# A change to a kernel

A Trainium2 kernel in Tile for eight cores. Each change is traced through the code before it is run; then its result is given, and at the end why.

## The inputs

From the reference program:

~~~python
kernel_name = 'mk_vit_tower_d1_tok_img256_2c0ea5'
~~~

The reference program's inputs, by name, type and shape, before any split over the cores:

~~~text
x: bfloat16 [4, 64, 512, 64]
L0_tok_W: bfloat16 [256, 1152]
L0_attn_W_qkv: bfloat16 [256, 768]
L0_attn_b_qkv: bfloat16 [768]
L0_attn_W_out: bfloat16 [256, 256]
L0_attn_b_out: bfloat16 [256]
L0_ffn_router_w: bfloat16 [8, 256]
L0_ffn_w1: bfloat16 [8, 256, 256]
L0_ffn_b1: bfloat16 [8, 256]
L0_ffn_w2: bfloat16 [8, 256, 256]
L0_ffn_b2: bfloat16 [8, 256]
~~~

## The kernel

This version passes the check below.

~~~python
from contextlib import ExitStack
import ml_dtypes
import numpy as np
import concourse.bass as bass
import concourse.tile as tile
from concourse import mybir
from concourse.libnrt import PhysicalAddress, logical_to_physical_core_id
from concourse.replica_groups import get_dma_mask_from_physical
BF = mybir.dt.bfloat16
F32 = mybir.dt.float32
ACT = mybir.ActivationFunctionType
ALU = mybir.AluOpType
AX = mybir.AxisListType
PS = bass.MemoryType.PSUM
GROUPS = [list(range(8))]
SHIFT = 1.0 / 16.0
ROWS = [
    (("R", 0), ("R", 8)), (("R", 2), ("R", 6)), (("R", 4), ("I", 4)), (("I", 2), ("I", 6)),
    (("R", 1), ("R", 7)), (("R", 3), ("R", 5)), (("I", 1), ("I", 7)), (("I", 3), ("I", 5)),
]
def _bf16(v):
    u = np.asarray(v, np.float32).view(np.uint32)
    r = (u + 0x7FFF + ((u >> 16) & 1)) & np.uint32(0xFFFF0000)
    return r.view(np.float32)
def _coef(kind, f, p):
    a = 2.0 * np.pi * ((f * p) % 16) / 16.0
    c = np.cos(a) if kind == "R" else -np.sin(a)
    return 0.0 if abs(c) < 1e-9 else c
def _dft_tables():
    scales = []
    for j in range(8):
        vals = sorted({abs(_coef(k, f, j)) for pr in ROWS for (k, f) in pr} - {0.0})
        s = np.linspace(1.0, 2.0, 20001)
        err = np.zeros_like(s)
        for v in vals:
            err = np.maximum(err, np.abs(_bf16((s * v).astype(np.float32)) / (s * v) - 1))
        scales.append(float(s[int(np.argmin(err))]))
    tab = np.zeros((8, 8, 2), np.float32)
    for j in range(8):
        for kt, pr in enumerate(ROWS):
            for h, (kind, f) in enumerate(pr):
                tab[j, kt, h] = _bf16(np.float32(scales[j] * _coef(kind, f, j)))
    return tab, scales
def _peer(arm, rank):
    node = arm.node_id_4
    logical = arm.logical - arm.logical % 8 + rank
    phys = logical_to_physical_core_id(logical, node, trn_type="TRN2")
    pa = PhysicalAddress.from_phys(phys, node_id=node)
    return pa, get_dma_mask_from_physical(arm.pa.phys, phys)
def _route(arm, src, dst):
    base, node = arm.logical - arm.logical % 8, arm.node_id_4
    a, b = (logical_to_physical_core_id(base + r, node, trn_type="TRN2") for r in (src, dst))
    return get_dma_mask_from_physical(a, b)
def input_shard_spec():
    return {"x": (("core_a", "core_b"), None, None, "hbm")}
def kernel(tc, ins, outs):
    nc = tc.nc
    x = ins["x"]
    out = outs[0]
    V, A, T, G, S = nc.vector, nc.scalar, nc.tensor, nc.gpsimd, nc.sync
    pid = nc.sync.partition_id()
    pid_sa = nc.partition_id(engines=(mybir.EngineType.SP, mybir.EngineType.Activation))
    tab, scales = _dft_tables()
    cst = np.zeros((128, 128 + 64 + 64 + 4), np.float32)
    cst[:, 0:128] = np.eye(128)
    cst[:, 128:192] = np.concatenate([np.eye(64), np.eye(64)], 0)
    for j in range(8):
        for kt in range(8):
            col = 192 + (j // 2) * 16 + kt * 2 + j % 2
            sign = -1.0 if kt >= 4 and j % 2 else 1.0
            cst[0:64, col] = sign * tab[j, kt, 0]
            cst[64:128, col] = sign * tab[j, kt, 1]
    for p in range(36):
        cst[p, 256 + p % 4] = 1.0
    cst_d = nc.inline_tensor(cst.astype(ml_dtypes.bfloat16), name="dftconst")
    mts = np.zeros((4, 128, 16, 64), np.float32)
    for jp in range(4):
        for p in range(128):
            mts[jp, p, :, p % 64] = cst[p, 192 + 16 * jp:192 + 16 * jp + 16]
    mts_d = nc.inline_tensor(mts.reshape(512, 1024).astype(ml_dtypes.bfloat16), name="dftmats")
    with ExitStack() as st:
        const = st.enter_context(tc.tile_pool(name="const", bufs=1))
        big = st.enter_context(tc.tile_pool(name="big", bufs=1))
        small = st.enter_context(tc.tile_pool(name="small", bufs=6))
        dram = st.enter_context(tc.tile_pool(name="dram", bufs=2, space=bass.MemoryType.DRAM))
        hA = big.tile([128, 16, 256], F32, name="hA")
        lnT = big.tile([128, 2, 2048], BF, name="lnT")
        q2T = big.tile([128, 2, 2048], BF, name="q2T")
        w1 = big.tile([128, 8, 2, 256], BF, name="w1")
        w2 = big.tile([128, 8, 2, 256], BF, name="w2")
        qp = st.enter_context(tc.tile_pool(name="qp", bufs=2))
        xst = ExitStack()
        xp = xst.enter_context(tc.tile_pool(name="xp", bufs=1))
        work = xst.enter_context(tc.tile_pool(name="work", bufs=3))
        cb = const.tile([128, 260], BF, name="cb")
        A.dma_start(out=cb[:], in_=cst_d[:, :])
        ident = cb[:, 0:128]
        Wn = const.tile([128, 2, 1152], BF, name="Wn")
        S.dma_start(out=Wn[:], in_=ins["L0_tok_W"][:, :].rearrange("(h p) f -> p h f", p=128))
        XR = [xp.tile([128, 8, 8, 32], BF, name=f"XR{c}") for c in range(4)]
        XA = xp.tile([128, 8, 32, 32], BF, name="XA")
        XB = xp.tile([128, 8, 32, 32], BF, name="XB")
        xr = x[0].rearrange("c (k q p) v -> q c k p v", k=32, q=2, p=8)
        Wqkv = const.tile([128, 2, 768], BF, name="Wqkv")
        Wo = const.tile([128, 2, 256], BF, name="Wo")
        g1 = const.tile([1, 1], F32, name="g1")
        G.memset(g1[:], 0.0)
        A.activation(g1[:], g1[:], ACT.Gelu)
        Ms = [xp.tile([128, 16, 64], BF, name=f"M{jp}") for jp in range(4)]
        for jp in range(2):
            S.dma_start(out=Ms[jp][:].rearrange("p q c -> p (q c)"), in_=mts_d[128 * jp:128 * jp + 128, :])
        boutb = const.tile([128, 256], BF, name="boutb")
        for ch in range(4):
            ks = slice(8 * ch, 8 * ch + 8)
            (A if ch == 0 else S).dma_start(out=XR[ch][64:128], in_=xr[1, :, ks])
            S.dma_start(out=XR[ch][0:64], in_=xr[0, :, ks])
            if ch == 0:
                for jp in range(2, 4):
                    S.dma_start(out=Ms[jp][:].rearrange("p q c -> p (q c)"), in_=mts_d[128 * jp:128 * jp + 128, :])
                S.dma_start(out=Wqkv[:], in_=ins["L0_attn_W_qkv"][:, :].rearrange("(h p) f -> p h f", p=128))
                S.dma_start(out=boutb[:], in_=ins["L0_attn_b_out"][:].partition_broadcast(128))
                S.dma_start(out=Wo[:], in_=ins["L0_attn_W_out"][:, :].rearrange("(h p) f -> p h f", p=128))
        sm = const.tile([38, 128], BF, name="sm")
        bkrow = const.tile([1, 256], BF, name="bkrow")
        xe = const.tile([64, 32], BF, name="xe")
        b2r = const.tile([128, 256], BF, name="b2r")
        S.dma_start(out=w1[:], in_=ins["L0_ffn_w1"][:, :, :].rearrange("e (h p) f -> p e h f", p=128))
        S.dma_start(out=w2[:], in_=ins["L0_ffn_w2"][:, :, :].rearrange("e (h p) f -> p e h f", p=128))
        bkv = const.tile([128, 256], BF, name="bkv")
        E0 = const.tile([128, 128], BF, name="E0")
        V.memset(E0[:], 0.0)
        V.memset(E0[0:1, :], 1.0 / (256.0 * SHIFT))
        onesn = const.tile([128, 128], BF, name="onesn")
        V.memset(onesn[:], -1.0 / 256.0)
        zero = const.tile([128, 128], BF, name="zero")
        G.memset(zero[:], 0.0)
        mhalf = const.tile([128, 4], F32, name="mhalf")
        G.memset(mhalf[:], -0.5)
        G.memset(bkv[:], 0.0)
        ones = const.tile([128, 128], BF, name="ones")
        V.memset(ones[:], 1.0)
        identf = const.tile([128, 128], F32, name="identf")
        revi = const.tile([128, 4, 8], F32, name="revi")
        scp = const.tile([128, 4], F32, name="scp")
        scm = const.tile([128, 4], F32, name="scm")
        for j in range(8):
            hs = slice(64 * (j % 2), 64 * (j % 2) + 64)
            G.memset(scp[hs, j // 2:j // 2 + 1], 1.0 / (4.0 * scales[j]))
            G.memset(scm[hs, j // 2:j // 2 + 1], -1.0 / (4.0 * scales[j]))
        WX = const.tile([128, 8, 256], BF, name="WX")
        Wqc = const.tile([128, 2, 256], BF, name="Wqc")
        WkA = const.tile([128, 2, 256], BF, name="WkA")
        Wvo = const.tile([128, 2, 256], BF, name="Wvo")
        smv = const.tile([128, 2], BF, name="smv")
        bvo = const.tile([128, 256], F32, name="bvo")
        smT = const.tile([128, 38], BF, name="smT")
        b1f = const.tile([128, 16], F32, name="b1f")
        bq1 = const.tile([128, 2], F32, name="bq1")
        b2z = const.tile([128, 4, 256], BF, name="b2z")
        mskf = const.tile([128, 4], F32, name="mskf")
        kvr = const.tile([128, 516], F32, name="kvr")
        KVP = const.tile([128, 2, 258], F32, name="KVP")
        KVb = const.tile([128, 2, 256], BF, name="KVb")
        invn = const.tile([128, 16], F32, name="invn")
        G.memset(KVP[:, :, 257:258], 0.0)
        def piece_even(ch, i):
            ks = slice(8 * ch, 8 * ch + 8)
            xq = XR[ch][:].rearrange("c k p v -> c p k v")
            d, sl = i % 2, i // 2
            src = d ^ sl
            V.tensor_copy(XA[64 * d:64 * d + 64, sl::2, ks, :], xq[64 * src:64 * src + 64, d::2])
        def piece_odd_first(ch, q):
            i, hf = q // 2, q % 2
            ks = slice(8 * ch, 8 * ch + 8)
            xq = XR[ch][:].rearrange("c k p v -> c p k v")
            sl = slice(i + 4 * hf, i + 4 * hf + 3, 2)
            A.activation(XB[64 * i:64 * i + 64, sl, ks, :], xq[64:128, sl], ACT.Copy)
        def piece_odd_second(ch, q):
            i, hf = q // 2, q % 2
            xq = XR[ch][:].rearrange("c k p v -> c p k v")
            d, lo = 1 - i, 1 if ch == 0 else 0
            dst = XB[64 * d:64 * d + 64, i + 4 * hf:i + 4 * hf + 3:2]
            G.tensor_copy(dst[:, :, 8 * ch + lo - 1:8 * ch + 7, :], xq[0:64, d + 4 * hf:d + 4 * hf + 3:2, lo:8, :])
            if ch == 3:
                G.tensor_copy(dst[:, :, 31, :], xe[:].unsqueeze(1).broadcast_to([64, 2, 32]))
        E = mybir.EngineType
        order = ExitStack()
        order.enter_context(tc.manual_schedule(engines={E.PE, E.Activation, E.DVE, E.Pool}))
        msum = const.tile([128, 2, 2], F32, name="msum")
        bm = const.tile([128, 2], F32, name="bm")
        mj = const.tile([128, 256], BF, name="mjunk")
        bks = const.tile([1, 2], F32, name="bks")
        with tc.tile_pool(name="prep", bufs=1) as prep, \
                tc.tile_pool(name="pps", bufs=1, space=PS) as pps:
            warm = pps.tile([128, 512], F32, name="warm")
            for _ in range(9):
                T.matmul(warm[:], lhsT=E0[:], rhs=ones[:].unsqueeze(1).broadcast_to([128, 4, 128]), start=True, stop=True)
            WT = prep.tile([128, 8, 256], BF, name="WT")
            gidx = {("R", f): f for f in range(9)}
            gidx.update({("I", f): 9 + f for f in range(9)})
            Wg = Wn[:].rearrange("p h (g c) -> p h g c", c=64)
            Wp = prep.tile([128, 8, 2, 2, 64], BF, name="Wp")
            G.dma_start(out=sm[0:16, :], in_=ins["L0_ffn_b1"][:, :].rearrange("e (h p) -> (e h) p", p=128))
            G.dma_start(out=sm[16:22, :], in_=ins["L0_attn_b_qkv"][:].rearrange("(a p) -> a p", p=128))
            G.dma_start(out=sm[22:38, :], in_=ins["L0_ffn_router_w"][:, :].rearrange("e (h p) -> (e h) p", p=128))
            G.dma_start(out=bkrow[:], in_=ins["L0_attn_b_qkv"][256:512].unsqueeze(0))
            G.dma_start(out=xe[:], in_=x[0, :, 511, :])
            for kt, (a, b) in enumerate(ROWS):
                ga, gb = gidx[a], gidx[b]
                V.tensor_copy(Wp[:, kt], Wg[:, :, ga:gb + 1:gb - ga, :])
            for k2 in range(4):
                pt = pps.tile([128, 2, 256], BF, name="pt", bufs=3)
                for i in range(2):
                    for h in range(2):
                        T.transpose(pt[:, i, 128 * h:128 * h + 128],
                                    Wp[:, 2 * k2 + i, h].rearrange("p g c -> p (g c)"), ident)
                if k2 % 2 == 0:
                    A.activation(WT[:, 2 * k2:2 * k2 + 2, :], pt[:], ACT.Copy)
                else:
                    V.tensor_copy(WT[:, 2 * k2:2 * k2 + 2, :], pt[:])
            for q in range(2):
                piece_even(0, q)
            pws = []
            for jp in range(4):
                pw = pps.tile([128, 2, 256], F32, name="pw", bufs=4)
                pws.append(pw)
                for par in range(2):
                    use = [kt for kt in range(4 * par, 4 * par + 4) if np.any(tab[2 * jp:2 * jp + 2, kt])]
                    for i, kt in enumerate(use):
                        T.matmul(pw[:, par, :], lhsT=Ms[jp][:, 2 * kt:2 * kt + 2, :].rearrange("p q c -> p (q c)"),
                                 rhs=WT[:, kt, :], start=i == 0, stop=i == len(use) - 1)
            for q in range(4):
                piece_odd_second(0, q)
            piece_odd_first(0, 0)
            piece_odd_first(0, 1)
            for jp in range(4):
                pw = pws[jp]
                if jp < 2:
                    piece_even(0, 2 + jp)
                Es = prep.tile([128, 256], F32, name="Es", bufs=2)
                A.activation(Es[:], pw[:, 0, :], ACT.Identity, scale=scp[:, jp:jp + 1])
                if jp < 2:
                    piece_odd_first(0, 2 + jp)
                if jp == 3:
                    A.activation(mj[0:1, :], bkrow[:], ACT.Copy, scale=1.0 / 256.0, accum_out=bks[:, 0:1])
                    continue
                for sl, sc in enumerate((scp, scm)):
                    V.scalar_tensor_tensor(WX[:, 2 * jp + sl, :], pw[:, 1, :], sc[:, jp:jp + 1], Es[:], ALU.mult, ALU.add)
            for sl, sc in enumerate((scp, scm)):
                V.scalar_tensor_tensor(WX[:, 6 + sl, :], pws[3][:, 1, :], sc[:, 3:4], Es[:], ALU.mult, ALU.add)
            for h in range(2):
                A.activation(mj[:], Wqkv[:, h, 256:512], ACT.Copy, scale=1.0 / 256.0, accum_out=msum[:, h, 1:2])
                V.tensor_scalar(WkA[:, h, :], Wqkv[:, h, 256:512], msum[:, h, 1:2], None, ALU.subtract)
            V.tensor_scalar(bkv[0:1, :], bkrow[:], bks[:, 0:1], None, ALU.subtract)
        kvst = ExitStack()
        kcc = kvst.enter_context(tc.collective(replica_groups=GROUPS, shared_outs=[kvr[:]], sems=1, stream="kv"))
        q4 = {}
        def q_mm(g, c, pq):
            ts = slice(512 * g, 512 * g + 512)
            for h in range(2):
                T.matmul(pq[:], lhsT=Wqc[:, h, 128 * c:128 * c + 128], rhs=lnT[:, h, ts],
                         start=h == 0, stop=h == 1)
        def q_sq(g, c, pq):
            A.activation(q2T[:, c, 512 * g:512 * g + 512], pq[:], ACT.Square, bias=bq1[:, c:c + 1], scale=1024.0)
        def q_4(g, c):
            ts = slice(512 * g, 512 * g + 512)
            q4[g, c] = qp.tile([128, 512], BF, name=f"q4{c}")
            V.tensor_tensor(q4[g, c][:], q2T[:, c, ts], q2T[:, c, ts], ALU.mult)
        def q_sum(g, pn):
            for tt in range(4):
                for c in range(2):
                    T.matmul(pn[:, tt:tt + 1], lhsT=q4[g, c][:, 128 * tt:128 * tt + 128],
                             rhs=ones[:, 0:1], start=c == 0, stop=c == 1)
        qs = {}
        def q_max(g, pn):
            qs[g] = small.tile([128, 4], F32, name="qs")
            V.tensor_scalar(qs[g][:], pn[:, 0:4], (1e-19 * 2.0 ** 20) ** 2, None, ALU.max)
        def q_pow(g):
            G.tensor_tensor(invn[:, 4 * g:4 * g + 4], qs[g][:], mhalf[:], ALU.pow)
        with tc.tile_pool(name="s1ps", bufs=1, space=PS, reuse_waits="tile") as sp:
            psG = [sp.tile([128, 512], F32, name=f"psG{c}") for c in range(2)]
            PH = [sp.tile([128, 512], F32, name=f"PH{i}") for i in range(3)]
            PT = sp.tile([128, 4, 128], BF, name="PT")
            PK = [sp.tile([128, 512], F32, name=f"PK{i}") for i in range(2)]
            mv, lnh, nmr, rstd, k2, k2s, k2p = {}, {}, {}, {}, {}, {}, {}
            def p_trans(t):
                for h in range(2):
                    T.transpose(PT[:, h, :], lnh[t][:, 128 * h:128 * h + 128], ident)
            def p_tok(t, lo=0, hi=8):
                j, o = t // 2, t % 2
                Xs = XA if o == 0 else XB
                for p in range(lo, hi):
                    T.matmul(PH[t % 3][:, 0:256], lhsT=Xs[:, p, 4 * j:4 * j + 4, :], rhs=WX[:, p, :],
                             start=p == 0, stop=p == 7)
            def p_keys(t):
                pk, ts = PK[t % 2], slice(128 * t, 128 * t + 128)
                for h in range(2):
                    T.matmul(pk[:, 0:256], lhsT=lnT[:, h, ts], rhs=WkA[:, h, :], start=h == 0, stop=h == 1)
            def p_gram(t):
                for c in range(2):
                    if t == 0:
                        T.matmul(psG[c][:, 0:384], lhsT=zero[:], rhs=ones[:].unsqueeze(1).broadcast_to([128, 3, 128]),
                                 start=True, stop=False, skip_group_check=True)
                    cs = slice(128 * c, 128 * c + 128)
                    T.matmul(psG[c][:, 0:256], lhsT=lnh[t][:, cs], rhs=k2p[t][:],
                             start=False, stop=t == 15, skip_group_check=True)
                    T.matmul(psG[c][:, 256:384], lhsT=k2p[t][:, cs], rhs=k2p[t][:, cs],
                             start=False, stop=t == 15, skip_group_check=True)
            def a_lnT(t):
                A.activation(lnT[:, :, 128 * t:128 * t + 128], PT[:, 0:2, :], ACT.Copy)
            def a_norm(t):
                lnh[t] = work.tile([128, 256], BF, name="lnh", bufs=5)
                A.activation(lnh[t][:], PH[t % 3][:, 0:256], ACT.Identity, bias=nmr[t][:], scale=rstd[t][:])
            def a_square(t):
                k2[t] = work.tile([128, 256], F32, name="k2")
                k2s[t] = small.tile([128, 1], F32, name="k2s")
                A.activation(k2[t][:], PK[t % 2][:, 0:256], ACT.Square, accum_out=k2s[t][:])
            def v_stats_k2p(t, u):
                if 0 <= t < 16:
                    st6 = small.tile([128, 6], F32, name="st6")
                    mv[t] = small.tile([128, 2], F32, name="mv")
                    V.bn_stats(st6[:], PH[t % 3][:, 0:256])
                if 0 <= u < 16:
                    rk = small.tile([128, 1], F32, name="rk")
                    V.tensor_scalar(k2s[u][:], k2s[u][:], 1e-7, None, ALU.add)
                if 0 <= t < 16:
                    V.bn_aggr(mv[t][:], st6[:])
                if 0 <= u < 16:
                    V.reciprocal(rk[:], k2s[u][:])
                if 0 <= t < 16:
                    V.tensor_scalar(mv[t][:, 1:2], mv[t][:, 1:2], 1e-5, None, ALU.add)
                    V.tensor_scalar(mv[t][:, 0:1], mv[t][:, 0:1], -1.0, None, ALU.mult)
                if 0 <= u < 16:
                    k2p[u] = work.tile([128, 256], BF, name="k2p")
                    V.tensor_scalar(k2p[u][:], k2[u][:], rk[:], None, ALU.mult)
            def v_h(t):
                V.tensor_tensor(hA[:, t, :], PH[t % 3][:, 0:256], boutb[:], ALU.add)
            def g_rstd(t):
                rstd[t] = small.tile([128, 1], F32, name="rstd")
                nmr[t] = small.tile([128, 1], F32, name="nmr")
                G.tensor_tensor(rstd[t][:], mv[t][:, 1:2], mhalf[:, 0:1], ALU.pow)
                G.tensor_scalar(nmr[t][:], mv[t][:, 0:1], rstd[t][:], SHIFT, ALU.mult, ALU.add)
            WvT = work.tile([128, 2, 256], BF, name="WvT", bufs=1)
            def values_weights(i):
                if i == 0:
                    for h in range(2):
                        T.matmul(psG[1][:, 256:512], lhsT=onesn[:], rhs=WkA[:, h, :], start=h == 0, stop=False)
                    T.matmul(psG[1][:, 256:512], lhsT=E0[:], rhs=bkv[:], start=False, stop=True)
                    for h in range(2):
                        V.tensor_tensor(WkA[:, h, :], WkA[:, h, :], psG[1][:, 256:512], ALU.add)
                    for c in range(2):
                        for h in range(2):
                            T.transpose(PT[:, 2 * c + h, :], Wqkv[:, h, 512 + 128 * c:512 + 128 * c + 128], ident)
                    A.activation(WvT[:].rearrange("p c f -> p (c f)"), PT[:].rearrange("p c f -> p (c f)"), ACT.Copy)
                elif i == 1:
                    for h in range(2):
                        for c in range(2):
                            T.matmul(psG[0][:, 256 * h:256 * h + 256], lhsT=WvT[:, c, 128 * h:128 * h + 128], rhs=Wo[:, c, :],
                                     start=c == 0, stop=c == 1)
                    A.activation(Wvo[:], psG[0][:].rearrange("p (h f) -> p h f", h=2), ACT.Copy)
                    T.transpose(PT[:, 0, 0:38], sm[:], cb[0:38, 0:38])
                    A.activation(smT[:], PT[:, 0, 0:38], ACT.Copy)
                    A.activation(smv[:], smT[:, 20:22], ACT.Copy, scale=1.0 / (256.0 * SHIFT))
                else:
                    for c in range(2):
                        T.matmul(psG[1][:, 0:256], lhsT=smv[:, c:c + 1].broadcast_to([128, 128]), rhs=Wo[:, c, :],
                                 start=c == 0, stop=False)
                    for h in range(2):
                        T.matmul(psG[1][:, 0:256], lhsT=onesn[:], rhs=Wvo[:, h, :], start=False, stop=h == 1)
                    T.matmul(psG[1][:, 256:258], lhsT=ones[:], rhs=smT[:, 16:18], start=True, stop=True)
                    A.activation(bvo[:], psG[1][:, 0:256], ACT.Copy)
                    A.activation(bm[:], psG[1][:, 256:258], ACT.Copy, scale=1.0 / 256.0)
                    A.activation(b1f[:], smT[:, 0:16], ACT.Copy)
            def q_shift(ps):
                for c in range(2):
                    for h in range(2):
                        T.matmul(ps[:, c:c + 1], lhsT=Wqc[:, h, 128 * c:128 * c + 128], rhs=ones[:, 0:1], start=h == 0, stop=h == 1)
                V.scalar_tensor_tensor(bq1[:], ps[:, 0:2], -1024.0 * SHIFT, bq1[:], ALU.mult, ALU.add)
            def late_weights(s):
                if s == 11:
                    G.memset(b2r[:], 0.0)
                    G.memset(b2r[32:64, :], 1.0)
                    G.dma_start(out=b2r[0:32, :], in_=ins["L0_ffn_b2"][:, :].unsqueeze(1).broadcast_to([8, 4, 256]))
                    G.tensor_tensor(bm[:, 0:1], bm[:, 0:1], bm[:, 1:2], ALU.add)
                    G.tensor_scalar(bq1[:], smT[:, 16:18], bm[:, 0:1], 1024.0, ALU.subtract, ALU.mult)
                elif s == 12:
                    for h in range(2):
                        A.activation(mj[:], Wqkv[:, h, 0:256], ACT.Copy, scale=1.0 / 256.0, accum_out=msum[:, h, 0:1])
                    for h in range(2):
                        G.tensor_tensor(Wvo[:, h, :], Wvo[:, h, :], bvo[:], ALU.add)
                elif s == 13:
                    for h in range(2):
                        V.tensor_scalar(Wqc[:, h, :], Wqkv[:, h, 0:256], msum[:, h, 0:1], None, ALU.subtract)
                elif s == 14:
                    G.tensor_copy(identf[:], ident)
                    G.tensor_copy(mskf[:], cb[:, 256:260])
                    for e in range(8):
                        G.memset(revi[:, :, e], float(8 - e))
            piece_odd_second(1, 0)
            piece_odd_first(1, 0)
            for s in range(19):
                n1 = s + 1
                t2 = 2 <= s < 18
                if s == 16:
                    q_shift(PK[0])
                if s < 16:
                    p_tok(s, 0, 4)
                if t2:
                    p_trans(s - 2)
                    a_lnT(s - 2)
                if s < 16:
                    p_tok(s, 4, 8)
                else:
                    q_mm((s - 16) // 2 if s < 18 else 1, (s - 16) % 2, PH[(1, 2, 0)[s - 16]])
                if s == 17:
                    q_sq(0, 0, PH[1])
                if 4 <= s < 16:
                    p_gram(s - 4)
                if 1 <= s < 17:
                    a_norm(s - 1)
                if s < 3:
                    values_weights(s)
                if t2:
                    p_keys(s - 2)
                    a_square(s - 2)
                if s == 18:
                    q_sq(0, 1, PH[2])
                    q_sq(1, 0, PH[0])
                if n1 < 12:
                    piece_odd_first(n1 // 4 + 1, n1 % 4)
                v_stats_k2p(s, s - 3)
                if n1 < 12:
                    piece_odd_second(n1 // 4 + 1, n1 % 4)
                if s < 16:
                    g_rstd(s)
                if s == 0:
                    piece_even(1, 0)
                if n1 < 12:
                    piece_even(n1 // 4 + 1, n1 % 4)
                if s < 16:
                    v_h(s)
                if s == 16:
                    p_gram(12)
                if s >= 16:
                    p_gram(s - 3)
                late_weights(s)
                if s == 18:
                    q_4(0, 0)
                    q_4(0, 1)
            junk = [work.tile([128, 128], F32, name=f"junk{c}", bufs=1) for c in range(2)]
            def kv_copy(c):
                A.activation(KVP[:, c, 0:256], psG[c][:, 0:256], ACT.Copy)
            def kv_norm(c):
                V.scalar_tensor_tensor(junk[c][:], psG[c][:, 256:384], 1.0, identf[:], ALU.mult, ALU.mult,
                                       accum_out=KVP[:, c, 256:257])
            kv_copy(0)
            kv_norm(1)
            kv_copy(1)
            kv_norm(0)
            q_sum(0, PK[0])
            q_max(0, PK[0])
            for arm in tc.SwitchCoreId([mybir.EngineType.Pool], n=256):
                pa, mask = _peer(arm, (arm.logical % 8) ^ 1)
                kcc.remote_dma(kvr[:], KVP[:].rearrange("p c f -> p (c f)"), remote_sem=kcc.sems[0],
                               pid=pa.pnc, routing_id=pa.rid, dma_engine_mask=mask)
                kcc.wait_inc(kcc.sems[0], bin(mask).count("1"), acquire=[kvr[:]])
            kvst.close()
            q_mm(1, 1, PH[1])
            q_mm(2, 0, PH[2])
            q_mm(2, 1, PH[0])
            q_sq(1, 1, PH[1])
            q_sq(2, 0, PH[2])
            q_sq(2, 1, PH[0])
            q_4(1, 0)
            q_4(1, 1)
            q_sum(1, PK[1])
            q_max(1, PK[1])
            q_mm(3, 0, PH[1])
            q_mm(3, 1, PH[2])
            q_sq(3, 0, PH[1])
            q_sq(3, 1, PH[2])
            q_4(2, 0)
            q_4(2, 1)
        xst.close()
        late = st.enter_context(tc.tile_pool(name="late", bufs=1))
        stg = late.tile([128, 8, 4096], BF, name="stg")
        xT = lnT
        ov = out[:, :, :].flatten().rearrange("(r v j k x) -> k v r j x", r=8, v=32, j=8, k=4, x=512)
        with tc.tile_pool(name="fps", bufs=1, space=PS, reuse_waits="tile") as sp, \
                tc.tile_pool(name="ffn", bufs=2) as fp, \
                tc.collective(replica_groups=GROUPS, shared_outs=[stg[:]], sems=12, stream="out") as occ:
            state = {}
            PB = sp.tile([128, 2, 256], F32, name="PB")
            PU = [sp.tile([128, 2, 2, 128], BF, name=f"PU{i}") for i in range(2)]
            rs_, s2_, s1_, mv_, cw_, l2_ = {}, {}, {}, {}, {}, {}
            def n_start(g):
                cw_[g] = fp.tile([128, 128], BF, name="cw")
                G.memset(cw_[g][:], 0.0)
                rs_[g] = small.tile([128, 4], F32, name="rs")
                s2_[g] = small.tile([128, 4], F32, name="s2")
                s1_[g] = small.tile([128, 4], F32, name="s1")
            def n_t2(g, tp, bank):
                for i in range(2):
                    t = 4 * g + 2 * tp + i
                    for c in range(2):
                        T.matmul(bank[:, i, :], lhsT=q2T[:, c, 128 * t:128 * t + 128], rhs=KVb[:, c, :],
                                 start=c == 0, stop=c == 1)
            def n_res(g, tp, bank):
                for i in range(2):
                    t = 4 * g + 2 * tp + i
                    V.scalar_tensor_tensor(hA[:, t, :], bank[:, i, :], invn[:, t:t + 1], hA[:, t, :], ALU.mult, ALU.add)
            def n_var(g, tp):
                mvg = mv_[g, tp] = small.tile([128, 2, 2], F32, name="mvg")
                ps = slice(2 * tp, 2 * tp + 2)
                sts = [small.tile([128, 6], F32, name="st6") for _ in range(2)]
                for i in range(2):
                    V.bn_stats(sts[i][:], hA[:, 4 * g + 2 * tp + i, :])
                for i in range(2):
                    V.bn_aggr(mvg[:, i, :], sts[i][:])
                V.tensor_scalar(rs_[g][:, ps], mvg[:, :, 1], 1e-5, None, ALU.add)
            def n_pow(g, tp):
                ps = slice(2 * tp, 2 * tp + 2)
                G.tensor_tensor(rs_[g][:, ps], rs_[g][:, ps], mhalf[:, 0:2], ALU.pow)
            def n_s2(g, tp):
                ps = slice(2 * tp, 2 * tp + 2)
                V.scalar_tensor_tensor(s2_[g][:, ps], mv_[g, tp][:, :, 0], -1.0, rs_[g][:, ps], ALU.mult, ALU.mult)
            def n_l2(g, tp):
                for i in range(2):
                    tt = 2 * tp + i
                    l2 = l2_[g, tt] = fp.tile([128, 256], BF, name="l2", bufs=4)
                    if g >= 2 or g == 0 and i == 0:
                        A.activation(l2[:], hA[:, 4 * g + tt, :], ACT.Identity, bias=s2_[g][:, tt:tt + 1],
                                     scale=rs_[g][:, tt:tt + 1])
                    else:
                        G.tensor_scalar(l2[:], hA[:, 4 * g + tt, :], rs_[g][:, tt:tt + 1], s2_[g][:, tt:tt + 1],
                                        ALU.mult, ALU.add)
            def n_tr(g, tp):
                for i in range(2):
                    for h in range(2):
                        T.transpose(PU[tp][:, h, i, :], l2_[g, 2 * tp + i][:, 128 * h:128 * h + 128], ident)
            def n_xT(g, tp):
                t0 = 512 * g + 256 * tp
                A.activation(xT[:, :, t0:t0 + 256], PU[tp][:].rearrange("p h t k -> p h (t k)"), ACT.Copy)
            def r_logits(g, bank):
                pL = bank[:, 0, 0:32].rearrange("p (t e) -> p t e", t=4)
                rw = smT[:, 22:38].rearrange("p (e h) -> p h e", h=2)
                for tt in range(4):
                    t = 4 * g + tt
                    for h in range(2):
                        T.matmul(pL[:, tt, :], lhsT=xT[:, h, 128 * t:128 * t + 128], rhs=rw[:, h, :], start=h == 0, stop=h == 1)
            sel_, gap_, th_ = {}, {}, {}
            def r_top(g, bank, between=lambda: None):
                pL = bank[:, 0, 0:32].rearrange("p (t e) -> p t e", t=4)
                L = fp.tile([128, 4, 8], F32, name="L")
                V.tensor_copy(L[:], pL)
                sel, mx = [], []
                for i in range(2):
                    m = small.tile([128, 4], F32, name=f"m{i}")
                    V.tensor_reduce(m[:], L[:], AX.X, ALU.max)
                    eq = fp.tile([128, 4, 8], F32, name=f"eq{i}")
                    V.tensor_tensor(eq[:], L[:], m[:].unsqueeze(2).broadcast_to([128, 4, 8]), ALU.is_equal)
                    if i == 1:
                        gap = gap_[g] = small.tile([128, 4], F32, name="gap")
                        V.tensor_tensor(gap[:], mx[0][:], m[:], ALU.subtract)
                    V.tensor_tensor(eq[:], eq[:], revi[:], ALU.mult)
                    r = small.tile([128, 4], F32, name=f"r{i}")
                    V.tensor_reduce(r[:], eq[:], AX.X, ALU.max)
                    V.tensor_tensor(eq[:], revi[:], r[:].unsqueeze(2).broadcast_to([128, 4, 8]), ALU.is_equal)
                    sel.append(eq)
                    mx.append(m)
                    if i == 0:
                        between()
                        V.scalar_tensor_tensor(L[:], eq[:], -3.0e38, L[:], ALU.mult, ALU.add)
                sel_[g] = sel
                V.tensor_scalar(s1_[g][:], rs_[g][:], 1.0, None, ALU.add)
            def r_tanh(g):
                th_[g] = small.tile([128, 4], F32, name="th")
                A.activation(th_[g][:], gap_[g][:], ACT.Tanh, scale=0.5)
            def r_cw(g):
                cw, sel, th = cw_[g], sel_[g], th_[g]
                wt = [small.tile([128, 4], F32, name=f"wt{i}") for i in range(2)]
                V.tensor_scalar(wt[0][:], th[:], 0.5, 0.5, ALU.mult, ALU.add)
                V.tensor_scalar(wt[1][:], th[:], -0.5, 0.5, ALU.mult, ALU.add)
                for i in range(2):
                    V.tensor_tensor(sel[i][:], sel[i][:], wt[i][:].unsqueeze(2).broadcast_to([128, 4, 8]), ALU.mult)
                V.tensor_tensor(cw[:, 0:32].rearrange("p (e t) -> p t e", t=4), sel[0][:], sel[1][:], ALU.add)
                V.tensor_copy(cw[:, 32:36], s2_[g][:])
            def r_cT(g):
                pc = PU[0][:, 0, 0, :]
                T.transpose(pc, cw_[g][:], ident)
                cT = fp.tile([128, 128], BF, name="cT")
                V.tensor_copy(cT[:], pc)
                cd = dram.tile([32, 128], BF, name="cd")
                G.dma_start(out=cd[:, :], in_=cT[0:32, :])
                state[g] = (cT, cd, s1_[g])
            def r_cB(g):
                cT, cd, s1 = state[g]
                cB = fp.tile([128, 8, 512], BF, name="cB")
                G.dma_start(out=cB[:].rearrange("p e t -> p (e t)"),
                            in_=cd[:, :].rearrange("a b -> (a b)").partition_broadcast(128))
                state[g] = (cT, cB, s1)
            def prelim(g):
                n_start(g)
                for tp in range(2):
                    n_t2(g, tp, PB)
                    n_res(g, tp, PB)
                    n_var(g, tp)
                    n_pow(g, tp)
                    n_s2(g, tp)
                    n_l2(g, tp)
                    yield
                for tp in range(2):
                    n_tr(g, tp)
                    n_xT(g, tp)
                    yield
                r_logits(g, PB)
                r_top(g, PB)
                r_tanh(g)
                r_cw(g)
                r_cT(g)
                r_cB(g)
                yield
            hTs = {}
            NH = 14
            def up(g, e, half=None):
                lo, n = (0, 512) if half is None else (256 * half, 256)
                ts = slice(512 * g + lo, 512 * g + lo + n)
                if (g, e) not in hTs:
                    hTs[g, e] = fp.tile([128, 2, 512], BF, name="hT", bufs=NH)
                hT = hTs[g, e]
                for m in range(2):
                    pg = sp.tile([128, 512], F32, name="pg", bufs=3)
                    for h in range(2):
                        T.matmul(pg[:, 0:n], lhsT=w1[:, e, h, 128 * m:128 * m + 128], rhs=xT[:, h, ts], start=h == 0, stop=h == 1)
                    A.activation(hT[:, m, lo:lo + n], pg[:, 0:n], ACT.Gelu, bias=b1f[:, 2 * e + m:2 * e + m + 1])
            def scale(g, e, half=None):
                ts = slice(0, 512) if half is None else slice(256 * half, 256 * half + 256)
                n = ts.stop - ts.start
                hT = hTs[g, e][:, :, ts]
                V.tensor_tensor(hT, hT, state[g][1][:, e, ts].unsqueeze(1).broadcast_to([128, 2, n]), ALU.mult)
            def down(g, tts):
                cT, _, s1 = state[g]
                acc = sp.tile([128, 2, 256], F32, name="acc", bufs=2)
                T.matmul(acc[:, 0:len(tts), :], lhsT=cT[:], rhs=b2z[:, tts[0]:tts[-1] + 1, :],
                         start=True, stop=False, skip_group_check=True)
                for i, tt in enumerate(tts):
                    for e in range(8):
                        for m in range(2):
                            T.matmul(acc[:, i, :], lhsT=hTs[g, e][:, m, 128 * tt:128 * tt + 128], rhs=w2[:, e, m, :],
                                     start=False, stop=e == 7 and m == 1, skip_group_check=True)
                    if i == len(tts) - 1:
                        for k, t2 in enumerate(tts):
                            V.scalar_tensor_tensor(stg[:, 0, 1024 * g + 256 * t2:1024 * g + 256 * t2 + 256], hA[:, 4 * g + t2, :],
                                                   s1[:, t2:t2 + 1], acc[:, k, :], ALU.mult, ALU.add)
                        chunk(g, 256 * tts[0], 256 * len(tts))
                    yield
            n_sent = iter(range(12))
            def chunk(g, lo, n):
                i = next(n_sent)
                sl = slice(1024 * g + lo, 1024 * g + lo + n)
                for arm in tc.SwitchCoreId([mybir.EngineType.Pool], n=256):
                    rank = arm.logical % 8
                    if rank:
                        pa, mask = _peer(arm, 0)
                        occ.remote_dma(stg[:, rank, sl], stg[:, 0, sl], remote_sem=occ.sems[i],
                                       pid=pa.pnc, routing_id=pa.rid, dma_engine_mask=mask)
                    else:
                        occ.wait_entry_barrier(synchronizes=[stg[:, 1:8, sl]])
                        inc = sum(bin(_route(arm, r, 0)).count("1") for r in range(1, 8))
                        occ.wait_inc(occ.sems[i], inc, acquire=[stg[:, 1:8, sl]])
                last.append((g, lo, n))
                if g < 3:
                    stores()
            last = []
            def stores():
                with tc.If((pid if last[0][0] < 3 else pid_sa) == 0):
                    for g, lo, n in last:
                        for k in range(4):
                            eng = A if g == 3 and k >= 2 else S
                            eng.dma_start(out=ov[k, :, :, 2 * g + lo // 512, lo % 512:lo % 512 + n],
                                          in_=stg[32 * k:32 * k + 32, :, 1024 * g + lo:1024 * g + lo + n])
                last.clear()
            def bank():
                return sp.tile([128, 2, 256], F32, name="acc", bufs=2)
            def vals_mm(g, tp, ps):
                for i in range(2):
                    t = 4 * g + 2 * tp + i
                    for h in range(2):
                        T.matmul(ps[:, 256 * i:256 * i + 256], lhsT=lnT[:, h, 128 * t:128 * t + 128], rhs=Wvo[:, h, :],
                                 start=h == 0, stop=h == 1)
            def vals_add(g, tp, ps):
                t = 4 * g + 2 * tp
                V.tensor_tensor(hA[:, t:t + 2, :].rearrange("p t f -> p (t f)"),
                                hA[:, t:t + 2, :].rearrange("p t f -> p (t f)"), ps[:], ALU.add)
            vb = {}
            def vals_copy(g, tp, ps):
                vb[g, tp] = fp.tile([128, 2, 256], BF, name="vb", bufs=4)
                A.activation(vb[g, tp][:].rearrange("p t f -> p (t f)"), ps[:], ACT.Copy)
            def vals_late(g, tp):
                for i in range(2):
                    t = 4 * g + 2 * tp + i
                    G.tensor_tensor(hA[:, t, :], hA[:, t, :], vb[g, tp][:, i, :], ALU.add)
            def pgb():
                return sp.tile([128, 512], F32, name="pg", bufs=3)
            def warm(n):
                wb = sp.tile([128, 512], F32, name="pg", bufs=3)
                for _ in range(n):
                    T.matmul(wb[:], lhsT=ident, rhs=WX[:, 0:2, :], start=True, stop=True)
            def b2_mask(tt):
                G.tensor_scalar(b2z[:, tt, :], b2r[:], mskf[:, tt:tt + 1], None, ALU.mult)
            p0, p1, p2 = pgb(), pgb(), pgb()
            a0, a1 = bank(), bank()
            vals_mm(0, 0, p0)
            vals_mm(0, 1, p1)
            vals_mm(1, 0, p2)
            vals_add(0, 0, p0)
            vals_add(0, 1, p1)
            GT = fp.tile([128, 2, 256], BF, name="GT", bufs=1)
            rn = small.tile([128, 2], F32, name="rn")
            kv2 = kvr[:].rearrange("p (c f) -> p c f", c=2)
            V.tensor_tensor(rn[:], KVP[:, :, 256], kv2[:, :, 256], ALU.add)
            V.tensor_scalar(rn[:], rn[:], 1e-24, None, ALU.max)
            G.tensor_tensor(rn[:], rn[:], mhalf[:, 0:2], ALU.pow)
            q_pow(0)
            q_pow(1)
            for c in range(2):
                V.tensor_tensor(GT[:, c, :], KVP[:, c, 0:256], kv2[:, c, 0:256], ALU.add)
            for k in range(2):
                for c in range(2):
                    T.matmul(a1[:, k, :], lhsT=GT[:, c, 128 * k:128 * k + 128], rhs=Wvo[:, c, :], start=c == 0, stop=c == 1)
            vals_add(1, 0, p2)
            for k in range(2):
                V.tensor_scalar(KVb[:, k, :], a1[:, k, :], rn[:, k:k + 1], 1.0 / 64.0, ALU.mult, ALU.mult)
            p0 = pgb()
            vals_mm(1, 1, p0)
            n_start(0)
            n_start(1)
            n_t2(0, 0, PB)
            n_t2(0, 1, a0)
            vals_add(1, 1, p0)
            for tt in range(2):
                b2_mask(tt)
            n_res(0, 0, PB)
            n_var(0, 0)
            n_pow(0, 0)
            n_res(0, 1, a0)
            a1 = bank()
            n_t2(1, 0, a1)
            p1 = pgb()
            vals_mm(2, 0, p1)
            vals_copy(2, 0, p1)
            n_t2(1, 1, PB)
            p2 = pgb()
            vals_mm(2, 1, p2)
            vals_copy(2, 1, p2)
            warm(2)
            n_s2(0, 0)
            n_var(0, 1)
            n_l2(0, 0)
            n_pow(0, 1)
            n_tr(0, 0)
            n_xT(0, 0)
            p1 = pgb()
            vals_mm(3, 0, p1)
            vals_copy(3, 0, p1)
            b2_mask(2)
            n_res(1, 0, a1)
            n_s2(0, 1)
            n_var(1, 0)
            n_l2(0, 1)
            n_pow(1, 0)
            up(0, 0, 0)
            n_tr(0, 1)
            p2 = pgb()
            vals_mm(3, 1, p2)
            n_xT(0, 1)
            vals_copy(3, 1, p2)
            n_res(1, 1, PB)
            n_s2(1, 0)
            n_l2(1, 0)
            up(0, 0, 1)
            r_logits(0, a0)
            n_var(1, 1)
            n_pow(1, 1)
            r_top(0, a0, between=lambda: n_s2(1, 1))
            n_l2(1, 1)
            up(0, 1)
            n_tr(1, 0)
            n_xT(1, 0)
            up(0, 2)
            r_tanh(0)
            r_cw(0)
            pn = a1[:].rearrange("p a b -> p (a b)")
            q_sum(2, pn)
            q_max(2, pn)
            up(0, 3)
            n_tr(1, 1)
            n_xT(1, 1)
            r_cT(0)
            q_4(3, 0)
            q_4(3, 1)
            b2_mask(3)
            up(0, 4)
            r_logits(1, PB)
            q_pow(2)
            r_cB(0)
            vals_late(2, 0)
            vals_late(2, 1)
            r_top(1, PB)
            up(0, 5)
            q_sum(3, pn)
            q_max(3, pn)
            q_pow(3)
            up(0, 6)
            up(0, 7)
            r_tanh(1)
            r_cw(1)
            up(1, 0)
            up(1, 1)
            r_cT(1)
            up(1, 2)
            up(1, 3)
            for e in range(8):
                scale(0, e, 0)
            r_cB(1)
            vals_late(3, 0)
            vals_late(3, 1)
            for e in range(8):
                scale(0, e, 1)
            for e in range(4, NH - 8):
                up(1, e)
            order.close()
            done, scaled = NH, 8
            pre = iter(())
            for g in range(4):
                if g < 2:
                    pre = prelim(g + 2)
                for tts in ((0, 1), (2, 3)) if g < 3 else ((0,), (1,), (2,), (3,)):
                    for _ in down(g, tts):
                        for _ in range(2):
                            if done < min(8 * g + 16, 32, 8 * g + NH + 2):
                                up(done // 8, done % 8)
                                done += 1
                            if scaled < done:
                                scale(scaled // 8, scaled % 8)
                                scaled += 1
                            next(pre, None)
            stores()
~~~

## The check

Each version is built for the chip and then run in the instruction-level simulator with its race detector on. The run must end, and the outputs must be finite and agree with the reference within bounds. A version can fail by a data race, a semaphore race, a deadlock, NaN or inf, wrong values, a read of memory that it has not written, or a refusal by the build. The simulator fills memory that was never written with NaN and refuses most reads of bytes that still belong to an earlier tile. Tile gives a tile its slot at its first write; tiles of one tag take their slots in the order in which the code first writes them, while other ready work may be reordered; a deadlock over slots is found when the kernel is built.

## Change 1, to the kernel above

~~~diff
--- before.py
+++ after.py
@@ -341,26 +341,26 @@
                 G.tensor_tensor(rstd[t][:], mv[t][:, 1:2], mhalf[:, 0:1], ALU.pow)
                 G.tensor_scalar(nmr[t][:], mv[t][:, 0:1], rstd[t][:], SHIFT, ALU.mult, ALU.add)
             WvT = work.tile([128, 2, 256], BF, name="WvT", bufs=1)
-            def values_weights(i):
+            def key_bias():
+                for h in range(2):
+                    T.matmul(psG[1][:, 256:512], lhsT=onesn[:], rhs=WkA[:, h, :], start=h == 0, stop=False)
+                T.matmul(psG[1][:, 256:512], lhsT=E0[:], rhs=bkv[:], start=False, stop=True)
+            def key_bias_add():
+                for h in range(2):
+                    V.tensor_tensor(WkA[:, h, :], WkA[:, h, :], psG[1][:, 256:512], ALU.add)
+            def values_pe(i):
                 if i == 0:
-                    for h in range(2):
-                        T.matmul(psG[1][:, 256:512], lhsT=onesn[:], rhs=WkA[:, h, :], start=h == 0, stop=False)
-                    T.matmul(psG[1][:, 256:512], lhsT=E0[:], rhs=bkv[:], start=False, stop=True)
-                    for h in range(2):
-                        V.tensor_tensor(WkA[:, h, :], WkA[:, h, :], psG[1][:, 256:512], ALU.add)
                     for c in range(2):
                         for h in range(2):
-                            T.transpose(PT[:, 2 * c + h, :], Wqkv[:, h, 512 + 128 * c:512 + 128 * c + 128], ident)
-                    A.activation(WvT[:].rearrange("p c f -> p (c f)"), PT[:].rearrange("p c f -> p (c f)"), ACT.Copy)
+                            T.matmul(psG[0][:, 256 * c + 128 * h:256 * c + 128 * h + 128],
+                                     lhsT=Wqkv[:, h, 512 + 128 * c:512 + 128 * c + 128], rhs=ident, start=True, stop=True)
                 elif i == 1:
+                    T.matmul(psG[1][:, 0:38], lhsT=sm[:], rhs=cb[0:38, 0:38], start=True, stop=True)
+                elif i == 2:
                     for h in range(2):
                         for c in range(2):
                             T.matmul(psG[0][:, 256 * h:256 * h + 256], lhsT=WvT[:, c, 128 * h:128 * h + 128], rhs=Wo[:, c, :],
                                      start=c == 0, stop=c == 1)
-                    A.activation(Wvo[:], psG[0][:].rearrange("p (h f) -> p h f", h=2), ACT.Copy)
-                    T.transpose(PT[:, 0, 0:38], sm[:], cb[0:38, 0:38])
-                    A.activation(smT[:], PT[:, 0, 0:38], ACT.Copy)
-                    A.activation(smv[:], smT[:, 20:22], ACT.Copy, scale=1.0 / (256.0 * SHIFT))
                 else:
                     for c in range(2):
                         T.matmul(psG[1][:, 0:256], lhsT=smv[:, c:c + 1].broadcast_to([128, 128]), rhs=Wo[:, c, :],
@@ -368,6 +368,15 @@
                     for h in range(2):
                         T.matmul(psG[1][:, 0:256], lhsT=onesn[:], rhs=Wvo[:, h, :], start=False, stop=h == 1)
                     T.matmul(psG[1][:, 256:258], lhsT=ones[:], rhs=smT[:, 16:18], start=True, stop=True)
+            def values_act(i):
+                if i == 0:
+                    A.activation(WvT[:].rearrange("p c f -> p (c f)"), psG[0][:], ACT.Copy)
+                elif i == 1:
+                    A.activation(smT[:], psG[1][:, 0:38], ACT.Copy)
+                    A.activation(smv[:], smT[:, 20:22], ACT.Copy, scale=1.0 / (256.0 * SHIFT))
+                elif i == 2:
+                    A.activation(Wvo[:], psG[0][:].rearrange("p (h f) -> p h f", h=2), ACT.Copy)
+                else:
                     A.activation(bvo[:], psG[1][:, 0:256], ACT.Copy)
                     A.activation(bm[:], psG[1][:, 256:258], ACT.Copy, scale=1.0 / 256.0)
                     A.activation(b1f[:], smT[:, 0:16], ACT.Copy)
@@ -396,7 +405,6 @@
                     G.tensor_copy(mskf[:], cb[:, 256:260])
                     for e in range(8):
                         G.memset(revi[:, :, e], float(8 - e))
-            piece_odd_second(1, 0)
             piece_odd_first(1, 0)
             for s in range(19):
                 n1 = s + 1
@@ -412,14 +420,19 @@
                     p_tok(s, 4, 8)
                 else:
                     q_mm((s - 16) // 2 if s < 18 else 1, (s - 16) % 2, PH[(1, 2, 0)[s - 16]])
+                if s == 0:
+                    key_bias()
+                    values_pe(0)
+                elif s in (1, 2, 4):
+                    values_pe(min(s, 3))
                 if s == 17:
                     q_sq(0, 0, PH[1])
-                if 4 <= s < 16:
+                if s == 5:
+                    p_gram(0)
+                if 5 <= s < 16:
                     p_gram(s - 4)
                 if 1 <= s < 17:
                     a_norm(s - 1)
-                if s < 3:
-                    values_weights(s)
                 if t2:
                     p_keys(s - 2)
                     a_square(s - 2)
@@ -428,17 +441,20 @@
                     q_sq(1, 0, PH[0])
                 if n1 < 12:
                     piece_odd_first(n1 // 4 + 1, n1 % 4)
+                if 1 <= s < 5:
+                    values_act(s - 1)
                 v_stats_k2p(s, s - 3)
-                if n1 < 12:
-                    piece_odd_second(n1 // 4 + 1, n1 % 4)
                 if s < 16:
                     g_rstd(s)
                 if s == 0:
+                    piece_odd_second(1, 0)
+                    key_bias_add()
                     piece_even(1, 0)
                 if n1 < 12:
+                    piece_odd_second(n1 // 4 + 1, n1 % 4)
                     piece_even(n1 // 4 + 1, n1 % 4)
-                if s < 16:
-                    v_h(s)
+                if 1 <= s < 17:
+                    v_h(s - 1)
                 if s == 16:
                     p_gram(12)
                 if s >= 16:
~~~

### Trace

1. The hunks in the diff's order.
 - `values_weights(0)` becomes `key_bias` (PE, psG[1] columns 256:512), `key_bias_add` (DVE, WkA) and `values_pe(0)`. The value-weight transposes become plain matmuls into psG[0] and no longer use PT.
 - The transpose of `sm` becomes a matmul into psG[1][:, 0:38] as `values_pe(1)`. The Wvo product is `values_pe(2)`, and the bias group is `values_pe(3)`.
 - `values_act(0..3)` holds the ScalarE copies to WvT, smT/smv, Wvo, and bvo/bm/b1f.
 - The pre-loop `piece_odd_second(1, 0)` moves into s == 0.
 - In the loop, PE stages run at s = 0, 1, 2, 4. `p_gram(0)` moves from s = 4 to s = 5, followed by `p_gram(1)`.
 - `values_act(s - 1)` runs at s = 1..4, `piece_odd_second` comes after `g_rstd`, and `v_h(s - 1)` runs at s = 1..16.

2. New operands of `values_pe(0)`. lhsT is `Wqkv[:, h, 512+128c : +128]`, K = 128 and M = 128, with rhs `ident`, N = 128. A matmul computes lhsT.T @ rhs, so the result is the transposed block. The old target `PT[:, 2c+h, :]` flattens to column 256c + 128h, and the new one is `psG[0][:, 256 * c + 128 * h : ...]`, so the layout agrees. Columns reach 512 fp32, exactly one bank. `values_act(0)` copies [128, 512] into WvT viewed as [128, 512]. The product with an identity holds bf16 values in fp32, so the cast back to bf16 loses nothing. This operand set closes.

3. Four matmuls into one bank all use `start=True`. Could a later one destroy an earlier block? The Trainium skill's PSUM page says that `first_mm` clears the written bits of the bank and not the data. Each block is a complete single-matmul group on its own columns, so nothing accumulates after the clear. Blocks 0:128, 128:256, 256:384 and 384:512 survive.

4. `values_pe(1)`: lhsT `sm[:]` is [38, 128] and rhs `cb[0:38, 0:38]` is [38, 38], giving [128, 38] in psG[1][:, 0:38]. Rows 0:16, 16:22 and 22:38 of sm are loaded by the three `G.dma_start(out=sm[...])` in prep, so no unwritten row enters the product. Since an identity product would spread a NaN across a row, this completeness matters, and it holds. `smT` is [128, 38] BF, a legal ScalarE destination.

5. Does the `start=True` at s = 1 on psG[1] upset the key-bias group in 256:512? `key_bias` at s = 0 issues h = 0 with start, h = 1, then the E0 matmul with `stop=True`; the group is finished. `key_bias_add` reads those columns at s = 0, earlier in code than `values_pe(1)`. DVE read and PE write touch the same bank, within one tile. Tile serializes any same-bank pair of two engines within a tensor, so no collision or lost read follows.

6. Does key_bias see the unmodified WkA, and does p_keys see the modified one? WkA is written in prep by `V.tensor_scalar(WkA[:, h, :], ...)`. `key_bias` reads it at s = 0, before `key_bias_add` in code. Both key-bias matmuls over h precede the adds over h, so neither half is shifted early. The first `p_keys(0)` is at s = 2. Each `V.tensor_tensor` has one PSUM input only. Closed.

7. Stages by hand.
 - s = 0: pe(0) fills psG[0].
 - s = 1: pe(1) fills psG[1][:, 0:38]; act(0) reads psG[0] into WvT.
 - s = 2: pe(2) overwrites psG[0] with WvT × Wo; act(1) reads psG[1][:, 0:38] into smT, then smv.
 - s = 3: there is no PE stage; act(2) reads psG[0] into Wvo.
 - s = 4: `min(s, 3)` gives 3. pe(3) reads smv (s = 2) and Wvo (s = 3), writing psG[1][:, 0:258]; act(3) follows later in the same trip.

 Every read has its writer earlier in the code, and each overwrite follows the last read. Tile records both directions of these dependencies.

8. In pe(3), the `start=True` on columns 256:258 comes after the 0:256 group ended at h == 1. The clear therefore cannot turn an addition into an overwrite.

9. Is psG free for the gram sums? act(3) at s = 4 is the last weight reader of psG[1], and act(2) at s = 3 of psG[0]. At s = 5, `p_gram(0)` opens with the zero matmul over 0:384 for each c. That clears stale sums and marks the columns written; the following `start=False` matmuls add. `p_gram(1)` follows in queue order. Then s = 6 gives t = 2, s = 15 gives t = 11, s = 16 gives 12 and 13, s = 17 gives 14, and s = 18 gives 15. Each t appears once, and `t == 15` stops.

10. Does the delayed `p_gram(0)` starve slots? k2p has 3 buffers, with k2p[0], [1], [2] written at s = 3, 4, 5, and [3] at s = 6. The release of k2p[0] comes from s = 5, so it is earlier. At s = 5 the reader of k2p[1] is used after its write at s = 4. lnh has 5 buffers: lnh[0..4] at s = 1..5, and lnh[5] at s = 6, after `p_gram(0)`. At s = 15, lnh[14] needs lnh[9], read by `p_gram(9)` at s = 13. No slot cycle arises.

11. Does the delayed `v_h` lose PH? `v_h(0)` at s = 1 reads PH[0], whose next writer is `p_tok(3)` at s = 3. In the middle, `v_h(7)` at s = 8 reads PH[1], rewritten by `p_tok(10)` at s = 10. At the end, `v_h(15)` at s = 16 reads PH[0]; the q_mm targets are PH[1] at s = 16, PH[2] at s = 17 and PH[0] at s = 18. PH[1] last served `v_h(13)` at s = 14. PH[2] served `v_h(14)` at s = 15. All sixteen hA rows are written before the next stage.

12. Is XB ready after the Pool move? Channel 1 with lo = 0 writes k = 7..14. The earliest reader is `p_tok(3)`, with j = 1 and k = 4..7. Pieces (1,0) and (1,1) go at s = 0, (1,2) at s = 1, and (1,3) at s = 2, all before s = 3. `piece_odd_second(2, 0)` at s = 3 writes k = 15 up, read first by `p_tok(7)`; its fourth piece is at s = 6. `p_tok(0)` and `p_tok(1)` use only k = 0..3 from channel 0. Closed.

13. Later readers: bm, smT, b1f, bvo and Wvo are now ready by s = 4, while `late_weights` starts at s = 11. PT is read only as `PT[:, 0:2, :]`, which `p_trans` writes in full. smT appears earlier than any router use.

14. Could the split engine orders deadlock? Under `manual_schedule` these engines follow the code, and every dependency found points backwards in it. No new semaphore, pool tag or collective appears.

15. The riskiest new access is the reuse of psG[1] for the 0:38 result between the key bias and the bias group. It closes on `values_act(1)` at s = 2 preceding `values_pe(3)` at s = 4, and on Tile's same-bank serialization. No fault was found at any place, so the forecast is a pass.

Verdict before the run: it passes the check (chance of passing: 94 in 100).

### Result

The version passed the check.

## Why change 1 passed

A near version read memory that it had not written, or went out of bounds:

~~~text
concourse.bass_interp.WorkerFailure: Worker process crashed during simulation: 1 (exit code 1), 2 (exit code 1), 3 (exit code 1), 4 (exit code 1), 5 (exit code 1), 6 (exit code 1), 7 (exit code 1), 8 (exit code 1)
Worker 1 raised RuntimeError: Attempt to read data for sbuf tensor Wvo_202 (id: 44) accessed memory that's uninitialized
(The other workers' errors are in this exception's `raised`, and on stderr.)
~~~

From that version to this one:

~~~diff
--- before.py
+++ after.py
@@ -424,8 +424,10 @@
                     key_bias()
                     values_pe(0)
-                elif s < 4:
-                    values_pe(s)
+                elif s in (1, 2, 4):
+                    values_pe(min(s, 3))
                 if s == 17:
                     q_sq(0, 0, PH[1])
+                if s == 5:
+                    p_gram(0)
                 if 5 <= s < 16:
                     p_gram(s - 4)
@@ -442,6 +444,4 @@
                 if 1 <= s < 5:
                     values_act(s - 1)
-                if s == 4:
-                    p_gram(0)
                 v_stats_k2p(s, s - 3)
                 if s < 16:
~~~

The place most easily broken is the bias group, which reads weights that ScalarE writes in another stage. `values_pe(3)` multiplies `onesn` by `Wvo[:, h, :]`, and `Wvo` is first written by `values_act(2)`, which `values_act(s - 1)` issues at s = 3, later in that trip than the point where the PE stages stand; the only other write, the in-place add of `bvo` in `late_weights`, comes at s = 12.

This version runs the PE stages under `elif s in (1, 2, 4):` with `values_pe(min(s, 3))`. The bias group is therefore traced at s = 4, after the write at s = 3, and its copy `values_act(3)` follows in the same trip. `p_gram(0)` at s = 5 then reuses both psG banks after their last weight readers, at s = 3 for psG[0] and s = 4 for psG[1].

The near version had `elif s < 4:` with `values_pe(s)`. Its `values_pe(3)` came at s = 3, before `values_act(2)` of that trip, so no earlier write existed for a dependency to point at. All eight workers crashed; worker 1's message names `Wvo_202` as uninitialized, which fits that read. The deciding rule comes from the code's order together with the message: a read traced before its first writer has nothing to wait for.

On a chip. No chip run of this version is shown, and a pass in the simulator leaves that open.

The trace in hindsight. Step 7 decided it: it places `values_act(2)` at s = 3 and pe(3) at s = 4, so `Wvo` is written before it is read. The near run breaks exactly that order. Step 15 ranked the reuse of psG[1] as the riskiest access, but the near run failed on `Wvo`, which step 7 had already closed. Step 14 rests on what the name `manual_schedule` suggests about engine order; the pass fits it. The build settles the slot doubt of step 10, and the pass also settles, for the simulator only, the PH doubt of step 11 and the XB doubt of step 12.

To carry over. When a chain of weight products is split into PE stages and ScalarE copies placed at different points of one loop trip, check for each PE stage that the copy writing its operand stands earlier in code, counting the position within the trip as well as the trip number.
